# Banded attention, two routed expert layers and a decayed linear memory

A Trainium2 kernel in raw Bass, and a series of changes to it. Each change is traced through the code, then its result is given.

The kernel gives each engine its own instruction stream in one block, and semaphores order the engines and many steps within one engine. After a batch's attention, vector places tokens in expert regions, gpsimd scatters their rows to HBM, and `tile_table` lists the tiles of 256 rows to process. Runtime loops walk those tiles in pairs, through `over_tiles` on every engine but tensor, which writes out its own: sync loads `xg`, tensor transposes it and multiplies it by weights split into `w_hi` and `w_lo`, scalar applies Gelu or Silu, and vector and scalar split the hidden values into `h_hi` and `h_lo` for the second product. Layer 1 also multiplies the Silu output by a second projection into `hid`. Buffers with a `par` index alternate between tiles, while `act_out` and, in layer 1, `hid` are single and are reused by every tile under `act_done`, `gated`, `gated_high` and `split_done`.

## The inputs

The reference program's inputs, by name, type and shape:

~~~text
L0_attn_x: float32 [8, 512, 128]
L0_attn_w_qkv: float32 [384, 128]
L0_attn_w_out: float32 [128, 128]
L0_attn_gamma: float32 [128]
L0_attn_beta: float32 [128]
L0_ffn_keys: float32 [16, 128]
L0_ffn_w1: float32 [16, 512, 128]
L0_ffn_b1: float32 [16, 512]
L0_ffn_w2: float32 [16, 128, 512]
L0_ffn_b2: float32 [16, 128]
L0_ffn_rw: float32 [16, 128]
L0_ffn_rb: float32 [16]
L1_attn_W_write: float32 [128, 128]
L1_attn_W_read: float32 [128, 128]
L1_attn_decay: float32 []
L1_attn_log_alpha: float32 []
L1_ffn_Wr: float32 [128, 8]
L1_ffn_Wg: float32 [8, 128, 512]
L1_ffn_Wu: float32 [8, 128, 512]
L1_ffn_Wd: float32 [8, 512, 128]
~~~

## The kernel

This version passes the check below. Parts that the changes do not touch are left out, as marked.

~~~python
from contextlib import ExitStack
import concourse.bass as bass
from concourse import mybir
F32 = mybir.dt.float32
BF16 = mybir.dt.bfloat16
U32 = mybir.dt.uint32
I32 = mybir.dt.int32
ALU = mybir.AluOpType
ACT = mybir.ActivationFunctionType
AX = mybir.AxisListType.X
P = 128
D = 128
B, L = 8, 512
T = L // P
NT = B * T
H, HD = 16, 8
HALF = 16
G = 4
WIN = [0, 96, 192, 288, 384]
QLO = [0, 112, 208, 304, 400, 512]
NW = len(WIN)
NQ = [QLO[w + 1] - QLO[w] for w in range(NW)]
V1 = HD + 1
EPS = 1e-5
NEG = -1.0e30
TILE = 256
S2 = TILE // P
HID = 512
NC_H = HID // P
CH = 512
E0, K0 = 16, 4
E1, K1 = 8, 2
REGION = B * L + TILE
W_COLS = 2 * E0 * HID + 3 * E1 * HID
CHUNKS = W_COLS // CH
CPB = CHUNKS // B
W1_AT, W2_AT = 0, E0 * HID
WG_AT = 2 * E0 * HID
WU_AT = WG_AT + E1 * HID
WD_AT = WU_AT + E1 * HID
SCALE = float(HD) ** -0.5
DEPTH_SCALE = 12.0 ** -0.5
DVE_STEPS = 26
STACK_BANK = [1, 1, 0, 1, 1, 0, 1, 0]
DVE_STEPS_1 = 21
DVE_STEPS_2 = 4
C_IDENT, C_NEG, C_IOTA, C_BASE, C_NHALF, C_ROW, C_STEP = 0, 128, 130, 146, 162, 166, 167
C_NMAT, C_CAUSAL = 183, 183 + L
C_EVEN = C_CAUSAL + L
C_COLS = C_EVEN + 1
CB_IDENT, CB_TRI, CB_ONES, CB_BAND, CB_SEL = 0, 128, 256, 384, 896
CB_COLS = CB_SEL + H * P
# ... lines 53 to 55 left out
PAIRS = max_tiles(E0, K0) // 2
class Chain:
    def __init__(self, eng, sem, base=0):
        self.eng, self.sem, self.base, self.n = eng, sem, base, 0
    def link(self, ins):
        ins.then_inc(self.sem, 1)
        self.n += 1
        self.eng.wait_ge(self.sem, self.base + self.n)
        return ins
    def mark(self, ins):
        ins.then_inc(self.sem, 1)
        self.n += 1
        return self.n
    def wait(self, n):
        self.eng.wait_ge(self.sem, self.base + n)
def bc(ap, axis, n):
    ap = ap.unsqueeze(axis)
    shape = list(ap.shape)
    shape[axis] = n
    return ap.to_broadcast(shape)
def program(nc, x_in, w_all, wq_s, wk_s, wv_t, wo_t, gamma, beta, keys_t, rw_t, rb, b1, b2,
            w_write, w_read_t, decay, log_alpha, wr, const, const_b, out):
    ctx = ExitStack()
    with ctx:
        scope = ctx
        def sb(name, shape, dt=F32):
            return scope.enter_context(nc.sbuf_tensor(name, shape, dt))
        def pb(name):
            return ctx.enter_context(nc.psum_tensor(name, [P, 512], F32))
        def sem(name):
            return ctx.enter_context(nc.semaphore(name))
        cf = sb("cf", [P, C_COLS])
        cb = sb("cb", [P, CB_COLS], BF16)
        ident = cf[:, C_IDENT:C_IDENT + P]
# ... lines 90 to 231 left out
        xs = [nc.dram_tensor(f"xs{n}", [experts[n] * REGION, D], F32).ap() for n in range(2)]
        ys = [nc.dram_tensor(f"ys{n}", [(tiles[n] + 2) * TILE, D], F32).ap() for n in range(2)]
# ... lines 234 to 248 left out
        def pair_of(name):
            return [sem(name + "0"), sem(name + "1")]
# ... lines 251 to 264 left out
        x_tiles = x_in.rearrange("b (t p) d -> p (b t) d", p=P)
        def tile_rounds(j, par):
            return 8 * (j - par)
        def more_pairs(eng, n):
            return eng.value_load(table[0:1, 2 * PAIRS + 2:2 * PAIRS + 3], min_val=B * L * top[n] // (2 * TILE) - 1,
                                  max_val=tiles[n] // 2 - 1)
        def experts_of(eng, n, p, count):
# ... lines 272 to 276 left out
            return values
        def over_tiles(eng, n, tile, ch=None, steps=0, use=True):
            more = more_pairs(eng, n)
            last_tile = 2 * more + 1
            def one(j, par, first, last, e_before, e):
                if ch:
                    ch.base, ch.n = steps * j, 0
                tile(j, par, first, last, e_before, e)
                assert not ch or ch.n == steps, ch.n
            def load(p, count):
                return experts_of(eng, n, p, count) if use else (None,) * count
            one(0, 0, True, False, None, load(0, 1)[0])
            with eng.Fori(0, more) as p:
                e0, e1, e2 = load(p, 3)
                one(2 * p + 1, 1, False, False, e0, e1)
                one(2 * p + 2, 0, False, False, e1, e2)
            e0, e1 = load(more, 2)
            one(last_tile, 1, False, True, e0, e1)
            return last_tile, e1
# ... lines 296 to 315 left out
        LOADS, LOADS_ACT, LOADS_LATER = 11, 4, 5
        def apart(eng):
            eng.nop(nofuse=True)
        block = ctx.enter_context(nc.Block())
        @block.sync
        def _(sp):
            for dst, src in [(xres[:, 0:T, :], x_tiles[:, 0:T, :]), (cf[:, 0:C_NMAT], const[:, 0:C_NMAT]),
# ... lines 323 to 325 left out
                             (dec[:, 0:1], decay.to_broadcast([P, 1])),
                             (dec[:, 1:2], log_alpha.to_broadcast([P, 1]))]:
                sp.dma_start(dst, src).then_inc(loaded, 16)
            for dst, src in [(xres[:, T:NT, :], x_tiles[:, T:NT, :]), (wo[:, :], wo_t), (b1_sb[:, :], b1),
                             (wr_sb[:, :], wr), (cf[:, C_NMAT:C_COLS], const[:, C_NMAT:C_COLS])]:
                sp.dma_start(dst, src).then_inc(loaded_later, 16)
            for k in range(2):
                sp.dma_start(w_raw[:, k, :], w_all[:, k * CH:(k + 1) * CH]).then_inc(raw_in[k], 16)
            with sp.Fori(1, CHUNKS // 2) as c:
                for k in range(2):
                    sp.wait_ge(lo_done, 2 * c + k - 1)
                    sp.dma_start(w_raw[:, k, :], w_all[:, bass.ds((2 * c + k) * CH, CH)]).then_inc(raw_in[k], 16)
            def fill_tails(n):
                sp.wait_ge(tails_ready[n], 1)
                for e in range(experts[n]):
                    row = sp.value_load(tails[0:1, e:e + 1], min_val=e * REGION, max_val=e * REGION + B * L)
                    sp.dma_start(xs[n][bass.ds(row, TILE), :].rearrange("(p s) d -> p (s d)", s=S2),
                                 zeros[:, :]).then_inc(tails_stored[n], 16)
                sp.wait_ge(tails_stored[n], 16 * experts[n])
                for par in range(2):
                    sp.wait_ge((scattered, scattered1)[n][par], 8 * B * T * top[n])
            def expert_tiles(n):
                def load(j, par):
                    row = sp.value_load(table[0:1, bass.ds(j, 1)], min_val=0, max_val=experts[n] * REGION - TILE)
                    sp.dma_start(xg[:, par, :, :].rearrange("p s d -> p (s d)"),
                                 xs[n][bass.ds(row, TILE), :].rearrange("(p s) d -> p (s d)", s=S2)
                                 ).then_inc(xg_loaded[n][par], 16)
                def tile(j, par, first, last, e_before, e):
                    if not last:
                        sp.wait_ge(g_turned[n], j + 1)
                        load(j + 2, par)
                sp.wait_ge(table_kept[n], 1)
                load(0, 0)
                load(1, 1)
                over_tiles(sp, n, tile, use=False)
                with sp.Fori(more_pairs(sp, n) + 1, tiles[n] // 2 + 1) as p:
                    for par in range(2):
                        sp.dma_start(ys[n][bass.ds((2 * p + par) * TILE, TILE), :].rearrange("(p s) d -> p (s d)", s=S2),
                                     zeros[:, :]).then_inc(slot_settled[n], 16)
            sp.wait_ge(x1_ready, B)
            sp.dma_start(b2_sb[:, :, :].rearrange("p e d -> p (e d)"), b2.to_broadcast([P, E0 * D])).then_inc(loaded, 16)
            fill_tails(0)
            expert_tiles(0)
            fill_tails(1)
            expert_tiles(1)
            for b in range(B):
                sp.wait_ge(out_ready, b + 1)
                sp.dma_start(out[b].rearrange("(t p) d -> p t d", p=P), ow[:, b % 2, :, :]).then_inc(o_stored[b % 2], 16)
            for par in range(2):
                sp.wait_ge(o_stored[par], 8 * B)
        @block.gpsimd
        def _(pool):
# ... lines 378 to 390 left out
            def low_of(win, w, g):
                pool.wait_ge(exp_done, G * win + g + 1)
                width = 4 * NQ[w]
                pool.tensor_tensor(prob_lo[:, g, 0:width], prob[:, g % 2, 0:width], prob_hi[:, g, 0:width],
                                   ALU.subtract).then_inc(low_odd, 1)
            def body(b, i, par, prev, nxt, nxt2):
                done = 0
# ... lines 398 to 422 left out
            def keep(n, b, par):
                pool.wait_ge(x1_ready, B * n + b + 1)
                apart(pool)
                pool.tensor_copy(xres[:, bass.ds(b * T, T), :], x1w[:, par, :, :]).then_inc(x1_kept, 1)
            def scatter(n, par, t, ks):
                for k in ks:
                    at = t * top[n] + k
                    pool.indirect_dma_start(
                        out=xs[n][:, :], out_offset=bass.IndirectOffsetOnAxis(sidx[:, par, at:at + 1], 0),
                        in_=x1w[:, par, t, :], in_offset=None).then_inc((scattered, scattered1)[n][par], 16)
            def send(n, b, par):
                pool.wait_ge(slots_ready[n], b + 1)
                apart(pool)
                for t in range(T):
                    scatter(n, par, t, range(top[n]))
# ... lines 438 to 443 left out
            def gather_rows(n, b, par):
                k_n = top[n]
                apart(pool)
                pool.tensor_copy(gidx[:, par, 0:T * k_n].rearrange("p (t k) -> p t k", t=T),
                                 gres[n][:, bass.ds(b * T, T), :]).then_inc(pool_step, 1)
                pool.wait_ge(pool_step, B * n + b + 1)
                apart(pool)
            def fetch(n, par, lo, hi):
                k_n = top[n]
                for at in range(lo, hi):
                    pool.indirect_dma_start(
                        out=gat[:, par, at // k_n, at % k_n, :], out_offset=None, in_=ys[n][:, :],
                        in_offset=bass.IndirectOffsetOnAxis(gidx[:, par, at:at + 1], 0)).then_inc(gathered[n][par], 16)
            def linear_body(b, i, par, nxt, nxt2):
                if nxt2:
# ... lines 459 to 474 left out
            def store_tiles(n):
                def rows(j):
                    return ys[n][bass.ds(j * TILE, TILE), :].rearrange("(p s) d -> p (s d)", s=S2)
                def tile(j, par, first, last, e_before, e):
                    pool.wait_ge(y_done[n], j + 1)
                    apart(pool)
                    pool.dma_start(rows(j), ysb[:, par, :, :].rearrange("p s d -> p (s d)")).then_inc(y_stored[n][par], 16)
                    pool.sem_inc(slot_settled[n], 16)
                pool.wait_ge(table_kept[n], 1)
                over_tiles(pool, n, tile, use=False)
            def outputs_stored(n):
                more = more_pairs(pool, n)
                for par in range(2):
                    pool.wait_ge(y_stored[n][par], 16 * more + 16)
                pool.wait_ge(slot_settled[n], 16 * (tiles[n] + 2))
                pool.wait_ge(xg_loaded[n][0], 16 * more + 32)
                pool.wait_ge(rows_ready[n], 1)
            rstd_of(0)
            rstd_of(1)
            over_attention(pool, body)
            pool.wait_ge(slots_ready[0], B - 1)
            for t in range(T):
                if t == 2:
                    rstd_of_y(B)
                scatter(0, 0, t, range(K0))
            send(0, B - 1, 1)
            keep(0, B - 2, 0)
            keep(0, B - 1, 1)
            store_tiles(0)
            outputs_stored(0)
            apart(pool)
            pool.memset(x2_t[:, 0:1], 0.0).then_inc(init_done, 1)
            gather(0, 0, 0)
            gather_rows(0, 1, 1)
            fetch(0, 1, 0, 8)
            rstd_of_y(B + 1)
            fetch(0, 1, 8, T * K0)
            over_batches(pool, linear_body)
            store_tiles(1)
            outputs_stored(1)
            gather(1, 0, 0)
            over_batches(pool, final_body)
        @block.vector
        def _(dve):
            ch = Chain(dve, dve_step)
            dve.wait_ge(loaded, 16 * LOADS)
            dve.wait_ge(init_done, 1)
            dve.tensor_tensor(keys2[:, :], keys_sb[:, 0, :], keys_sb[:, 0, :], ALU.mult).then_inc(keys_ready, 1)
            dve.scalar_tensor_tensor(out=g_route[:, :], in0=keys_sb[:, 0, :], scalar=2.0, in1=keys_sb[:, 1, :],
                                     op0=ALU.mult, op1=ALU.add)
            dve.wait_ge(routes_ready, 1)
            ch.link(dve.tensor_tensor(c_route[:, :], rb_sb[:, :], rt_lg[:, 0, :], ALU.subtract))
            def stats(src, st, m, v, ready):
                for t in range(T):
                    ins = dve.bn_stats(st[:, t, :], src(t))
# ... lines 530 to 533 left out
                ch.link(ins)
                dve.tensor_scalar(v[:, :], m[:, :, 1], EPS, None, ALU.add).then_inc(ready, 1)
            def prep_stats(b):
                stats(lambda t: xres[:, b * T + t, :], stat, mv, ve, var_ready)
# ... lines 538 to 544 left out
            def prep_stack(b, par, j):
                dve.wait_ge(half_ready, 2 * G * b + j + 1)
                dst = (qst if j < G else kst)[:, par, j % G, :]
                dve.scalar_tensor_tensor(out=dst, in0=hi16[:, j % 2, :], scalar=neg_low[:, j // G:j // G + 1],
                                         in1=proj[STACK_BANK[j]][:, :], op0=ALU.mult,
                                         op1=ALU.add).then_inc(stack_ready, 1)
            def value_low(b, par):
                for part, (bank, ws) in enumerate(((proj[1], range(0, 4)), (proj[0], range(4, 5)))):
# ... lines 553 to 563 left out
            def prob_low(win, w, g):
                dve.wait_ge(exp_done, G * win + g + 1)
                width = 4 * NQ[w]
                dve.tensor_tensor(prob_lo[:, g, 0:width], prob[:, g % 2, 0:width], prob_hi[:, g, 0:width],
                                  ALU.subtract).then_inc(low_even, 1)
            def split_max(win):
                dve.wait_ge(nm_ready, win + 1)
                ch.link(dve.tensor_copy(nm_t[0:H, :], nm_ps))
                dve.tensor_tensor(nm_t[32:32 + H, :], nm_ps, nm_t[0:H, :], ALU.subtract).then_inc(nm_split, 1)
            def divide(win, beside=None):
                dve.wait_ge(av_ready, win + 1)
# ... lines 575 to 609 left out
            def take_ranks(n, b, ranks):
                e_n = experts[n]
                dve.wait_ge(rank_ready[n], b + 1)
                dve.tensor_tensor(r2[:, :, 0:e_n], ranks[:, :, 0:e_n], bc(base_e[:, 0:e_n], 1, T),
                                  ALU.add).then_inc(rank_used[n], 1)
            def weigh(n, b):
                e_n, k_n = experts[n], top[n]
                dve.wait_ge(mask_ready[n], b + 1)
                ch.link(dve.tensor_reduce(msum[:, 0:e_n], mask[:, :, 0:e_n].rearrange("p t e -> p e t"), AX.X, ALU.add))
                dve.wait_ge(e_ready[n], b + 1)
                ch.link(dve.tensor_reduce(ssum[:, :], etop[:, :, 0:k_n], AX.X, ALU.add))
                ch.link(dve.reciprocal(rsum[:, :], ssum[:, :]))
                if n == 1:
                    ch.link(dve.tensor_scalar(rsum[:, :], rsum[:, :], DEPTH_SCALE, None, ALU.mult))
                dve.tensor_tensor(wres[:, bass.ds(b * T, T), 0:k_n], etop[:, :, 0:k_n], bc(rsum[:, :], 2, k_n), ALU.mult)
            def place(n, b, par):
                e_n, k_n = experts[n], top[n]
                oh = oneh[:, :, 0:k_n, 0:e_n]
                dve.wait_ge(rank_used[n], b + 1)
                ch.link(dve.tensor_tensor(carry[n][:, :], carry[n][:, :], msum[:, 0:e_n], ALU.add))
                dve.tensor_copy(carry_b[n][:, :], carry[n][:, :]).then_inc(carry_ready[n], 1)
                for k in range(k_n):
                    ins = dve.tensor_tensor(pr[:, :, k, 0:e_n], oh[:, :, k, :], r2[:, :, 0:e_n], ALU.mult)
                ch.link(ins)
                ch.link(dve.tensor_reduce(slf[:, 0:T * k_n].rearrange("p (t k) -> p t k", t=T),
                                          pr[:, :, 0:k_n, 0:e_n], AX.X, ALU.add))
                dve.tensor_copy(sidx[:, par, 0:T * k_n], slf[:, 0:T * k_n]).then_inc(slots_ready[n], 1)
                dve.tensor_copy(eres[n][:, bass.ds(b * T, T), :], idf[:, :, 0:k_n])
                ch.link(dve.tensor_copy(sres[n][:, bass.ds(b * T, T), :],
                                        slf[:, 0:T * k_n].rearrange("p (t k) -> p t k", t=T)))
            def tile_table(n):
                e_n = experts[n]
                dve.wait_ge(cnt_ready[n], 1)
                ch.link(dve.tensor_copy(cnt[:, 0:e_n], xbank[:, 0:e_n]))
                dve.tensor_tensor(tails[0:1, 0:e_n], cnt[0:1, 0:e_n], base_e[0:1, 0:e_n], ALU.add).then_inc(tails_ready[n], 1)
                ch.link(dve.tensor_tensor(over[:, 0:e_n, :], cnt[:, 0:e_n].unsqueeze(2).to_broadcast([P, e_n, E0]),
                                          bc(steps, 1, e_n), ALU.is_gt))
                ch.link(dve.tensor_reduce(ntile[:, 0:e_n], over[:, 0:e_n, :], AX.X, ALU.add))
                ch.link(dve.tensor_tensor_scan(ntile_sum[:, 0:e_n], ones_f[:, 0:e_n], ntile[:, 0:e_n], 0.0, ALU.mult, ALU.add))
                ch.link(dve.tensor_scalar(past[:, 0:e_n], ntile_sum[:, 0:e_n], row_no, None, ALU.is_le))
                ch.link(dve.tensor_tensor(past_n[:, 0:e_n], past[:, 0:e_n], ntile[:, 0:e_n], ALU.mult))
                dve.tensor_reduce(tile_e[:, 0:1], past[:, 0:e_n], AX.X, ALU.add)
                ch.link(dve.tensor_reduce(tile_e[:, 1:2], past_n[:, 0:e_n], AX.X, ALU.add))
                dve.tensor_tensor(tile_e[:, 2:3], row_no, tile_e[:, 1:2], ALU.subtract)
                ch.link(dve.tensor_scalar(tile_e[:, 3:4], tile_e[:, 0:1], e_n - 0.5, None, ALU.is_lt))
                ch.link(dve.tensor_scalar(tile_e[:, 2:3], tile_e[:, 2:3], float(TILE), None, ALU.mult))
                ch.link(dve.scalar_tensor_tensor(out=tile_e[:, 2:3], in0=tile_e[:, 0:1], scalar=float(REGION),
                                                 in1=tile_e[:, 2:3], op0=ALU.mult, op1=ALU.add))
                dve.tensor_tensor(tile_e[:, 4:5], tile_e[:, 0:1], tile_e[:, 3:4], ALU.mult)
                dve.tensor_tensor(tile_e[:, 5:6], tile_e[:, 2:3], tile_e[:, 3:4], ALU.mult).then_inc(table_ready[n], 1)
                ch.link(dve.tensor_tensor(shift[:, 0:e_n], ntile_sum[:, 0:e_n], ntile[:, 0:e_n], ALU.subtract))
                ch.link(dve.tensor_scalar(shift[:, 0:e_n], shift[:, 0:e_n], float(TILE), None, ALU.mult))
                ch.link(dve.tensor_tensor(shift[:, 0:e_n], shift[:, 0:e_n], base_e[:, 0:e_n], ALU.subtract))
                dve.wait_ge(table_turned[n], 1)
                in_pairs = xbank[0:1, 0:P].rearrange("o (p two) -> o p two", two=2)
                dve.tensor_copy(quads[0:1, :, 0:2], in_pairs[:, 0:PAIRS, :])
                dve.tensor_copy(quads[0:1, :, 2:4], in_pairs[:, 1:PAIRS + 1, :])
                dve.tensor_copy(table[0:1, 0:2 * PAIRS + 2], xbank[0:1, P:P + 2 * PAIRS + 2])
                dve.tensor_copy(table[0:1, 2 * PAIRS + 2:2 * PAIRS + 3], xbank[0:1, 2 * P:2 * P + 1]).then_inc(table_kept[n], 1)
            def expert_tiles(n):
                ch = Chain(dve, tile_step[n])
                def lo_of(j, par):
                    dve.wait_ge(xhi_done[n], j + 1)
                    dve.tensor_tensor(xt_lo[:, par, :], xt_bank[:, 0:TILE], xt_hi[:, par, :],
                                      ALU.subtract).then_inc(xlo_done[n], 1)
                def split(j, par, half, src):
                    c = slice(2 * half, 2 * half + 2)
                    ch.link(dve.tensor_copy(h_hi[:, par, c, :], src[:, c, :]))
                    dve.tensor_tensor(h_lo[:, par, c, :], src[:, c, :], h_hi[:, par, c, :],
                                      ALU.subtract).then_inc(split_done[n], 1)
                def take_out(j, par, e):
                    dve.wait_ge(yp_ready[n], j + 1)
                    dve.wait_ge(y_stored[n][par], tile_rounds(j, par))
                    src = y_bank[par][:, 0:S2 * D].rearrange("p (s d) -> p s d", s=S2)
                    dve.tensor_tensor(ysb[:, par, :, :], src, b2_sb[:, bass.ds(e, 1), :].to_broadcast([P, S2, D]),
                                      ALU.add).then_inc(y_done[n], 1)
                def tile(j, par, first, last, e_before, e):
                    if not last:
                        lo_of(j + 1, 1 - par)
                    if n == 0:
                        for half in range(2):
                            dve.wait_ge(act_done[n], 2 * j + half + 1)
                            split(j, par, half, act_out)
                    else:
                        dve.wait_ge(split_done[n], 2 * j)
                        for c in range(NC_H):
                            dve.wait_ge(act_done[n], NC_H * j + c + 1)
                            dve.tensor_tensor(hid[:, c, :], act_out[:, c, :], h_bank[c][:, TILE:2 * TILE],
                                              ALU.mult).then_inc(gated, 1)
                        for half in range(2):
                            c = slice(2 * half, 2 * half + 2)
                            dve.wait_ge(gated_high, 2 * j + half + 1)
                            dve.tensor_tensor(h_lo[:, par, c, :], hid[:, c, :], h_hi[:, par, c, :],
                                              ALU.subtract).then_inc(split_done[n], 1)
                    if n == 0 and not first:
                        take_out(j - 1, 1 - par, e_before)
                dve.wait_ge(table_kept[n], 1)
                lo_of(0, 0)
                last_tile, e = over_tiles(dve, n, tile, ch, 2 if n == 0 else 0, use=n == 0)
                if n == 0:
                    take_out(last_tile, 1, e)
                else:
                    dve.wait_ge(split_done[n], 2 * last_tile + 2)
                    apart(dve)
            def output_rows(n):
                e_n, m = experts[n], NT * top[n]
                sel_e = choice[:, 0:m, 0:e_n]
                ch.link(dve.tensor_tensor(sel_e, bc(iota_e[:, 0:e_n], 1, m),
                                          bc(eres[n][:, :, :].rearrange("p t k -> p (t k)"), 2, e_n), ALU.is_equal))
                ch.link(dve.tensor_tensor(sel_e, sel_e, bc(shift[:, 0:e_n], 1, m), ALU.mult))
                rows = eres[n][:, :, :].rearrange("p t k -> p (t k)")
                ch.link(dve.tensor_reduce(rows, sel_e, AX.X, ALU.add))
                ch.link(dve.tensor_tensor(rows, rows, sres[n][:, :, :].rearrange("p t k -> p (t k)"), ALU.add))
                dve.tensor_copy(gres[n][:, :, :].rearrange("p t k -> p (t k)"), rows).then_inc(rows_ready[n], 1)
            def combine(n, b, count, par, ks):
                k_n = top[n]
# ... lines 726 to 752 left out
            def linear_body(b, i, par, nxt, nxt2):
# ... lines 754 to 756 left out
                for e in range(T):
# ... lines 758 to 760 left out
                    dve.tensor_tensor(pm[:, e, 0:L - e * P], ws_bank[e % 2][:, 0:L - e * P],
                                      decay_m[:, 0:L - e * P], ALU.mult).then_inc(decayed, 1)
                more((2, 3))
                if nxt:
                    y_stats()
                dve.wait_ge(reads_ready, b + 1)
                dve.scalar_tensor_tensor(out=y3[:, :, :].rearrange("p t d -> p (t d)"),
                                         in0=x2w[:, :, :].rearrange("p t d -> p (t d)"), scalar=2.0,
                                         in1=r_bank[:, :], op0=ALU.mult, op1=ALU.add).then_inc(y3_ready, 1)
                dve.wait_ge(y3_ready, b + 1)
                stats(lambda t: y3[:, t, :], stat3, mv3, ve3, var3_ready)
# ... lines 772 to 876 left out
            divide(B * NW - 1, lambda: take_ranks(0, B - 2, rk_ps))
            weigh(0, B - 2)
            place(0, B - 2, 0)
            residual(B - 1)
            residual_stats(B - 1)
            normalise(B - 1, B // 2 - 1, 1)
            take_logits(0, B - 1)
            choose(0)
            mark(0)
            weigh(0, B - 1)
            take_ranks(0, B - 1, rk_ps)
            place(0, B - 1, 1)
            tile_table(0)
            output_rows(0)
            expert_tiles(0)
            dve.wait_ge(expd_ready, 1)
            dve.tensor_tensor(decay_m[:, :], decay_m[:, :], causal, ALU.mult).then_inc(decay_ready, 1)
            dve.wait_ge(decay_ready, 1)
            combine(0, 0, 1, 0, range(K0))
            y_stats()
            x2_apply(0)
            over_batches(dve, counted(linear_body, DVE_STEPS_1))
            tile_table(1)
            output_rows(1)
            expert_tiles(1)
            dve.wait_ge(x1_kept, 2 * B)
            over_batches(dve, counted(final_body, DVE_STEPS_2))
        @block.scalar
        def _(act):
            for dst, src in [(wqs[:, :], wq_s), (wks[:, :], wk_s), (cb[:, :], const_b), (wv[:, :], wv_t)]:
                act.dma_start(dst, src).then_inc(loaded_act, 16)
            act.wait_ge(loaded, 16 * LOADS)
            def prep(b):
                act.wait_ge(xhat_turned, b + 1)
                nc.scalar.activation(xn_t[:, :], proj[0][:, :], ACT.Identity, bias=gb[:, 1:2],
                                     scale=gb[:, 0:1]).then_inc(xn_ready, 1)
            def half(b, j):
                act.wait_ge(proj_ready, 2 * G * b + j + 1)
                nc.scalar.copy(hi16[:, j % 2, :], proj[STACK_BANK[j]][:, :]).then_inc(half_ready, 1)
            def values(b, par):
                act.wait_ge(v_ready, 2 * b + 1)
# ... lines 918 to 924 left out
            def keep_turned(win, w):
                lo, hi = QLO[w], QLO[w + 1]
                act.wait_ge(ao_turned, win + 1)
                nc.scalar.copy(ao_t[:, lo:hi], ao_ps[:, 0:NQ[w]]).then_inc(ao_copied, 1)
            def probs(win, w, g):
                act.wait_ge(st_ready, G * win + g + 1)
# ... lines 931 to 936 left out
            def copy_x1(b):
                act.wait_ge(x1_turned, b + 1)
                nc.scalar.copy(x1_t, proj[0][:, :]).then_inc(x1_copied, 1)
            def body(b, i, par, prev, nxt, nxt2):
                done = 0
# ... lines 942 to 969 left out
                                       w_raw[:, (par * CPB + k) % 2, :]).then_inc(hi_done, 1)
                        done = k + 1
            def route(n, b):
                act.wait_ge(d_ready[n], b + 1)
                nc.scalar.activation(etop[:, :, 0:top[n]], dtop[:, :, 0:top[n]], ACT.Exp).then_inc(e_ready[n], 1)
            def expert_tiles(n):
                def hi_of(j, par):
                    act.wait_ge(g_turned[n], j + 1)
                    nc.scalar.copy(xt_hi[:, par, :], xt_bank[:, 0:TILE]).then_inc(xhi_done[n], 1)
                def tile(j, par, first, last, e_before, e):
                    if not last:
                        hi_of(j + 1, 1 - par)
                    if n == 0:
                        act.wait_ge(split_done[n], 2 * j)
                    else:
                        act.wait_ge(gated, NC_H * j)
                    for c in range(NC_H):
                        if n == 0:
                            if c % 2 == 0:
                                act.wait_ge(h_ready[n], 2 * j + c // 2 + 1)
                            ins = nc.scalar.activation(
                                act_out[:, c, :], h_bank[2 * par + c // 2][:, (c % 2) * TILE:(c % 2 + 1) * TILE],
                                ACT.Gelu, bias=b1_sb[:, bass.ds(e * NC_H + c, 1)])
                            if c % 2 == 1:
                                ins.then_inc(act_done[n], 1)
                        else:
                            act.wait_ge(h_ready[n], NC_H * j + c + 1)
                            nc.scalar.activation(act_out[:, c, :], h_bank[c][:, 0:TILE],
                                                 ACT.Silu).then_inc(act_done[n], 1)
                    if n == 1:
                        for half in range(2):
                            c = slice(2 * half, 2 * half + 2)
                            act.wait_ge(gated, NC_H * j + 2 * half + 2)
                            nc.scalar.copy(h_hi[:, par, c, :], hid[:, c, :]).then_inc(gated_high, 1)
                        if not first:
                            take_out(j - 1, 1 - par)
                def take_out(j, par):
                    act.wait_ge(yp_ready[n], j + 1)
                    act.wait_ge(y_stored[n][par], tile_rounds(j, par))
                    nc.scalar.copy(ysb[:, par, :, :], y_bank[par][:, 0:S2 * D].rearrange("p (s d) -> p s d", s=S2)
                                   ).then_inc(y_done[n], 1)
                act.wait_ge(table_kept[n], 1)
                hi_of(0, 0)
                last_tile, _ = over_tiles(act, n, tile, use=n == 0)
                if n == 1:
                    take_out(last_tile, 1)
            def keep_x2_turned(b):
                act.wait_ge(x2_turned, b + 1)
                nc.scalar.copy(x2_t[:, 1:L + 1], proj[1][:, :]).then_inc(x2_copied, 1)
            def linear_body(b, i, par, nxt, nxt2):
                act.wait_ge(vv_ready, b + 1)
                nc.scalar.copy(vv[:, :, :].rearrange("p t d -> p (t d)"), v_bank[:, :]).then_inc(vv_copied, 1)
                if nxt:
                    keep_x2_turned(b + 1)
                act.wait_ge(x1_turned, B + b + 1)
                nc.scalar.copy(x1_t, xbank[:, :]).then_inc(x1_copied, 1)
                nc.scalar.copy(xres[:, bass.ds(b * T, T), :], x1w[:, par, :, :]).then_inc(x1_kept, 1)
                route(1, b)
            nc.scalar.activation(dexp[:, :], dec[:, 0:1], ACT.Exp, scale=-1.0).then_inc(gamma_ready, 1)
            nc.scalar.activation(alpha[:, :], dec[:, 1:2], ACT.Exp).then_inc(gamma_ready, 1)
            act.wait_ge(gamma_ready, 2)
            nc.scalar.activation(dlog[:, :], dexp[:, :], ACT.Ln, bias=1.0).then_inc(dlog_ready, 1)
            act.wait_ge(wc_ready, 1)
            nc.scalar.activation(wc[:, :], avbank[:, 0:D], ACT.Identity, scale=alpha[:, 0:1])
            act.wait_ge(init_done, 1)
            prep(0)
            for j in range(2 * G):
                half(0, j)
            values(0, 0)
            over_attention(act, body)
            keep_turned(B * NW - 1, NW - 1)
            copy_x1(B - 1)
            route(0, B - 1)
            expert_tiles(0)
            act.wait_ge(dlog_ready, 1)
            act.wait_ge(init_done, 2)
            act.wait_ge(loaded_later, 16 * LOADS_LATER)
            nc.scalar.activation(decay_m[:, :], nmat, ACT.Exp, scale=dlog[:, 0:1]).then_inc(expd_ready, 1)
            keep_x2_turned(0)
            over_batches(act, linear_body)
            expert_tiles(1)
        @block.tensor
        def _(pe):
            pe.wait_ge(loaded, 16 * LOADS)
            pe.wait_ge(keys_ready, 1)
            pe.wait_ge(init_done, 1)
# ... lines 1056 to 1062 left out
            def stacks(b, j):
                if j >= 1:
                    pe.wait_ge(stack_ready, 2 * G * b + max(j - 1, 1) + (j == 4))
                src = (wqs if j < G else wks)[:, (j % G) * P:(j % G + 1) * P]
                pe.matmul(proj[STACK_BANK[j]][:, :], src, xn_t[:, :], start=True, stop=True).then_inc(proj_ready, 1)
            def values(b):
                pe.wait_ge(stack_ready, 2 * G * b + 7)
# ... lines 1070 to 1074 left out
                pe.matmul(proj[0][:, 0:P], xn_t[:, WIN[4]:WIN[4] + P], wv[:, :], start=True,
                          stop=True).then_inc(v_ready, 1)
            def scores(win, w, par, g, first=False):
                if not first or g >= 2:
                    pe.wait_ge(max_done, G * win + g - 1)
# ... lines 1080 to 1187 left out
            def turn_x1(count, par, bank):
                pe.wait_ge(x1_ready, count)
                for t in range(T):
                    ins = pe.transpose(bank[:, t * P:(t + 1) * P], x1w[:, par, t, :], ident)
                ins.then_inc(x1_turned, 1)
            def logits(n, b, dst):
                pe.wait_ge(x1_copied, B * n + b + 1)
                for t in range(T):
                    ins = pe.matmul(dst[:, t, 0:experts[n]], x1_t[:, t * P:(t + 1) * P], (g_route, wr_sb)[n][:, :],
                                    start=True, stop=True)
                ins.then_inc(lg_ready[n], 1)
            def ranks(n, b, dst):
                e_n = experts[n]
                pe.wait_ge(mask_ready[n], b + 1)
                if not (type(b) is int and b == 0):
                    pe.wait_ge(carry_ready[n], b)
                dst, mk = dst[:, :, 0:e_n], mask[:, :, 0:e_n]
                pe.matmul(dst, tri, mk, start=True, stop=True)
                for t in range(T - 1):
                    pe.matmul(dst[:, t + 1:T, :], ones_b, bc(mk[:, t, :], 1, T - 1 - t), start=False,
                              stop=True, skip_group_check=True)
                pe.matmul(dst, ones_b, bc(carry_b[n][:, :], 1, T), start=False, stop=True,
                          skip_group_check=True).then_inc(rank_ready[n], 1)
            def tile_table(n):
                pe.wait_ge(carry_ready[n], B)
                pe.wait_ge(rank_used[n], B)
                pe.matmul(xbank[:, 0:experts[n]], ones_b, carry_b[n][:, :], start=True, stop=True).then_inc(cnt_ready[n], 1)
                pe.wait_ge(table_ready[n], 1)
                for c in range(2):
                    pe.transpose(xbank[0:1, c * P:(c + 1) * P], tile_e[:, 4 + c:5 + c], ident)
                ins = pe.matmul(xbank[0:1, 2 * P:2 * P + 1], tile_e[:, 3:4], even, start=True, stop=True)
                ins.then_inc(table_turned[n], 1)
                pe.wait_ge(table_kept[n], 1)
            def expert_tiles(n):
                def turn_rows(j, par):
                    pe.wait_ge(xg_loaded[n][par], 8 * (j - par) + 16)
                    pe.wait_ge(xlo_done[n], j)
                    for k in range(S2):
                        ins = pe.transpose(xt_bank[:, k * P:(k + 1) * P], xg[:, par, k, :], ident)
                    ins.then_inc(g_turned[n], 1)
                def hidden_chunk(dst, w_at, e, c, par):
                    at = e * HID + (w_at + c * P)
                    w_h, w_l = w_hi[:, bass.ds(at, P)], w_lo[:, bass.ds(at, P)]
                    pe.matmul(dst, w_h, xt_hi[:, par, :], start=True, stop=False)
                    pe.matmul(dst, w_h, xt_lo[:, par, :], start=False, stop=False)
                    return pe.matmul(dst, w_l, xt_hi[:, par, :], start=False, stop=True)
                def outputs(j, par, e):
                    pe.wait_ge(y_done[n], j)
                    for half in range(2):
                        pe.wait_ge(split_done[n], 2 * j + half + 1)
                        for k in range(S2):
                            dst, rows = y_bank[par][:, k * D:(k + 1) * D], slice(k * P, (k + 1) * P)
                            for c in (2 * half, 2 * half + 1):
                                at = e * HID + ((W2_AT, WD_AT)[n] + c * D)
                                w_h, w_l = w_hi[:, bass.ds(at, D)], w_lo[:, bass.ds(at, D)]
                                for m, (x, w) in enumerate(((h_hi, w_h), (h_hi, w_l), (h_lo, w_h))):
                                    ins = pe.matmul(dst, x[:, par, c, rows], w, start=(c == 0 and m == 0 and k == 0),
                                                    stop=True, skip_group_check=True)
                    ins.then_inc(yp_ready[n], 1)
                def hidden(j, par, e):
                    pe.wait_ge(xlo_done[n], j + 1)
                    for c in range(NC_H):
                        if n == 0:
                            ins = hidden_chunk(h_bank[2 * par + c // 2][:, (c % 2) * TILE:(c % 2 + 1) * TILE], W1_AT, e, c, par)
                            if c % 2 == 1:
                                ins.then_inc(h_ready[n], 1)
                        else:
                            if not (type(j) is int and j == 0):
                                pe.wait_ge(gated, NC_H * j - NC_H + c + 1)
                            hidden_chunk(h_bank[c][:, 0:TILE], WG_AT, e, c, par)
                            hidden_chunk(h_bank[c][:, TILE:2 * TILE], WU_AT, e, c, par).then_inc(h_ready[n], 1)
                more = more_pairs(pe, n)
                e0, e1 = experts_of(pe, n, 0, 2)
                turn_rows(0, 0)
                turn_rows(1, 1)
                hidden(0, 0, e0)
                turn_rows(2, 0)
                hidden(1, 1, e1)
                with pe.Fori(0, more) as p:
                    e0, e1, e2, e3 = experts_of(pe, n, p, 4)
                    outputs(2 * p, 0, e0)
                    turn_rows(2 * p + 3, 1)
                    hidden(2 * p + 2, 0, e2)
                    outputs(2 * p + 1, 1, e1)
                    turn_rows(2 * p + 4, 0)
                    hidden(2 * p + 3, 1, e3)
                e0, e1 = experts_of(pe, n, more, 2)
                outputs(2 * more, 0, e0)
                outputs(2 * more + 1, 1, e1)
            def turn_x2(b):
                pe.wait_ge(x2_ready, b + 1)
                for t in range(T):
                    ins = pe.transpose(proj[1][:, t * P:(t + 1) * P], x2w[:, t, :], ident)
                ins.then_inc(x2_turned, 1)
# ... lines 1282 to 1313 left out
                scores(0, 0, 0, g, first=True)
            pe.wait_ge(loaded_later, 16 * LOADS_LATER)
            over_attention(pe, body)
            last_of = (B * NW - 1, NW - 1, 1)
            weighted(*last_of, 2)
            weighted(*last_of, 3)
            ranks(0, B - 2, rk_ps)
            turn_out(B * NW - 1)
            project_out(B - 1)
            turn_x1(B, 1, proj[0])
            logits(0, B - 1, lg_ps)
            ranks(0, B - 1, rk_ps)
            tile_table(0)
            expert_tiles(0)
            turn_x2(0)
            over_batches(pe, linear_body)
            tile_table(1)
            expert_tiles(1)
def constants():
    import numpy as np
    row = np.arange(P)
    cf = np.zeros((P, C_COLS), np.float32)
    cf[:, C_IDENT:C_IDENT + P] = np.eye(P)
    part = row % 32 // HD
    cf[:, C_NEG] = -1.0 * (part >= 2)
# ... lines 1339 to 1352 left out
    cb[:, CB_BAND:CB_BAND + 4 * P] = np.tile(np.where(abs(row[:, None] - row[None, :]) <= HALF, 0, NEG), 4)
# ... lines 1354 to 1358 left out
def kernel(**inputs):
# ... lines 1360 to 1397 left out
    args = [nc.dram_tensor(k, v.shape, mybir.dt.from_np(v.dtype), kind="ExternalInput").ap()
            for k, v in arrays.items()]
    out = nc.dram_tensor("out", (B, L, D), F32, kind="ExternalOutput").ap()
# ... lines 1401 to 1403 left out
~~~

## The check

Each version is built for the chip and then run in the instruction-level simulator with its race detector on. The run must end, and the outputs must be finite and agree with the reference within bounds. A version can fail by a data race (a PSUM bank conflict among them), a semaphore race, a deadlock, NaN or inf, wrong values, a read of memory that it has not written, or a refusal by the build. The simulator fills memory that was never written with NaN and refuses most reads of bytes that still belong to an earlier tile.

## Change 1, to the kernel above

~~~diff
--- before.py
+++ after.py
@@ -979,10 +979,7 @@
                 def tile(j, par, first, last, e_before, e):
                     if not last:
                         hi_of(j + 1, 1 - par)
-                    if n == 0:
-                        act.wait_ge(split_done[n], 2 * j)
-                    else:
-                        act.wait_ge(gated, NC_H * j)
+                    act.wait_ge(split_done[n], 2 * j)
                     for c in range(NC_H):
                         if n == 0:
                             if c % 2 == 0:
~~~

In `expert_tiles` on the scalar engine, the wait at the head of each tile becomes `split_done[n]` at `2 * j` for both layers, where layer 1 waited on `gated` at `NC_H * j`. Two things are to be checked: whether `split_done[1]` at `2 * j` implies every read of `act_out` by the previous tile is finished, and whether that count is reachable from `gated_high` increments already issued.

In layer 1 `act_out` is read by vector's four products into `hid[:, c, :]`, each adding one to `gated`. Scalar copies a half of `hid` into `h_hi` only after `act.wait_ge(gated, NC_H * j + 2 * half + 2)`; for half 1 of tile j - 1 that is 4(j - 1) + 4 = 4j. The copy raises `gated_high`, vector's subtraction of that half waits on it, and the subtraction's completion brings `split_done[1]` to 2j. A count of 2j therefore lies behind `gated` at 4j, so all four reads are finished before tile j's Silu writes `act_out`. At j = 0 the wait asks for 0.

By the head of tile j scalar has issued 2j copies that raise `gated_high`, and the last subtraction of tile j - 1 asks for 2(j - 1) + 2 = 2j. Vector's earlier waits on scalar in that tile, `act_done` up to 4j and `xhi_done` at j + 1, are served by scalar instructions of tile j - 1 or before, `hi_of(j, ...)` among them. Nothing behind the new wait is needed to open it, so no circle forms.

Verdict: it passes the check.

Result: the version passed the check.

## Change 2, to the kernel above

This one passes the check and is taken as given; some later changes start from it.

~~~diff
--- before.py
+++ after.py
@@ -74,7 +74,7 @@
     shape[axis] = n
     return ap.to_broadcast(shape)
 def program(nc, x_in, w_all, wq_s, wk_s, wv_t, wo_t, gamma, beta, keys_t, rw_t, rb, b1, b2,
-            w_write, w_read_t, decay, log_alpha, wr, const, const_b, out):
+            w_write, w_read_t, decay, log_alpha, wr, const, const_b, out, stop=9):
     ctx = ExitStack()
     with ctx:
         scope = ctx
@@ -500,6 +500,8 @@
             send(0, B - 1, 1)
             keep(0, B - 2, 0)
             keep(0, B - 1, 1)
+            if stop == 1:
+                return
             store_tiles(0)
             outputs_stored(0)
             apart(pool)
~~~

## Change 3, on top of change 2

This one passes the check and is taken as given; a later change starts from it.

~~~diff
--- before.py
+++ after.py
@@ -335,6 +335,13 @@
                 for k in range(2):
                     sp.wait_ge(lo_done, 2 * c + k - 1)
                     sp.dma_start(w_raw[:, k, :], w_all[:, bass.ds((2 * c + k) * CH, CH)]).then_inc(raw_in[k], 16)
+            if stop == 1:
+                sp.wait_ge(x1_kept, B)
+                sp.wait_ge(scattered[0], 16 * 16 * B // 2)
+                sp.wait_ge(scattered[1], 16 * 16 * B // 2)
+                sp.dma_start(out.rearrange("b (t p) d -> p (b t) d", p=P), xres[:, :, :]).then_inc(stored, 16)
+                sp.wait_ge(stored, 16)
+                return
             def fill_tails(n):
                 sp.wait_ge(tails_ready[n], 1)
                 for e in range(experts[n]):
@@ -888,6 +895,8 @@
             weigh(0, B - 1)
             take_ranks(0, B - 1, rk_ps)
             place(0, B - 1, 1)
+            if stop == 1:
+                return
             tile_table(0)
             output_rows(0)
             expert_tiles(0)
@@ -1042,6 +1051,8 @@
             keep_turned(B * NW - 1, NW - 1)
             copy_x1(B - 1)
             route(0, B - 1)
+            if stop == 1:
+                return
             expert_tiles(0)
             act.wait_ge(dlog_ready, 1)
             act.wait_ge(init_done, 2)
@@ -1325,6 +1336,8 @@
             turn_x1(B, 1, proj[0])
             logits(0, B - 1, lg_ps)
             ranks(0, B - 1, rk_ps)
+            if stop == 1:
+                return
             tile_table(0)
             expert_tiles(0)
             turn_x2(0)
~~~

## Change 4, on top of change 2

~~~diff
--- before.py
+++ after.py
@@ -500,8 +500,6 @@
             send(0, B - 1, 1)
             keep(0, B - 2, 0)
             keep(0, B - 1, 1)
-            if stop == 1:
-                return
             store_tiles(0)
             outputs_stored(0)
             apart(pool)
@@ -693,7 +691,6 @@
                             dve.wait_ge(act_done[n], 2 * j + half + 1)
                             split(j, par, half, act_out)
                     else:
-                        dve.wait_ge(split_done[n], 2 * j)
                         for c in range(NC_H):
                             dve.wait_ge(act_done[n], NC_H * j + c + 1)
                             dve.tensor_tensor(hid[:, c, :], act_out[:, c, :], h_bank[c][:, TILE:2 * TILE],
@@ -710,9 +707,6 @@
                 last_tile, e = over_tiles(dve, n, tile, ch, 2 if n == 0 else 0, use=n == 0)
                 if n == 0:
                     take_out(last_tile, 1, e)
-                else:
-                    dve.wait_ge(split_done[n], 2 * last_tile + 2)
-                    apart(dve)
             def output_rows(n):
                 e_n, m = experts[n], NT * top[n]
                 sel_e = choice[:, 0:m, 0:e_n]
@@ -888,6 +882,8 @@
             weigh(0, B - 1)
             take_ranks(0, B - 1, rk_ps)
             place(0, B - 1, 1)
+            if stop == 1:
+                return
             tile_table(0)
             output_rows(0)
             expert_tiles(0)
@@ -1042,6 +1038,8 @@
             keep_turned(B * NW - 1, NW - 1)
             copy_x1(B - 1)
             route(0, B - 1)
+            if stop == 1:
+                return
             expert_tiles(0)
             act.wait_ge(dlog_ready, 1)
             act.wait_ge(init_done, 2)
@@ -1325,6 +1323,8 @@
             turn_x1(B, 1, proj[0])
             logits(0, B - 1, lg_ps)
             ranks(0, B - 1, rk_ps)
+            if stop == 1:
+                return
             tile_table(0)
             expert_tiles(0)
             turn_x2(0)
~~~

The change moves the `stop == 1` return from gpsimd to the vector, scalar and tensor blocks, and removes the vector engine's two layer-1 waits on `split_done` with the trailing `apart(dve)`. Two things are to be checked: whether each tile's writes of `hid` stay ordered after the previous tile's `h_lo` subtractions read it, and whether the last `h_lo` subtractions stay ordered before conflicting accesses in `final_body`.

In layer 1 vector writes `hid` by four products per tile and reads it by two subtractions, which raise only `split_done[1]`. The products of tile j now wait on `act_done` alone. Behind it, scalar waits on `gated` at 4j and tensor's `hidden` on `gated` at `NC_H * j - NC_H + c + 1`; both counts come from products that precede tile j - 1's subtractions. `lo_of(j + 1)` leads back to `lo_of(j)`, ahead of them too, and through tensor's order to `outputs(j - 2)`, whose `split_done` count ends at tile j - 2. Tensor's `outputs(j - 1)` does wait on `split_done`, but it stands after `hidden(j)`.

So at j = 1 the product of chunk 0 overwrites `hid` with no semaphore behind tile 0's first subtraction, a data race. What is shown broken is the checker's rule: the stale reads that the Trainium skill's VectorE page measured on one engine are of a read after a write, and this is a write after a read.

The last subtractions lose their closing wait too, and `x1_kept` counts copies by gpsimd and by scalar, which issues its own before its `expert_tiles(1)`. That point comes after every tile, so `hid` is met first.

Verdict: it fails with a data race.

Result: the version failed with a data race.

~~~text
RaceCondition: Single-core race (core 0)
WRITE(hid) without proper synchronization with prior op READ(hid) which is DVE instruction #2085, but this WRITE is only synchronized with DVE instructions through #2084.
Prior Instruction I-5293 : DVE TensorTensor wait:S[gated_high]>=1 out=[dt.bfloat16@h_lo_set:[[2048, 128], [1, 512]]] in=[dt.float32@hid_set:[[1024, 128], [1, 512]], dt.bfloat16@h_hi_set:[[2048, 128], [1, 512]]] op=AluOpType.subtract  update:S[split_done1]++1
Current Instruction I-5314 : DVE TensorTensor wait:S[act_done1]>=R[DVE_tmp_5311] out=[dt.float32@hid_set:[[1024, 128], [1, 256]]] in=[dt.float32@act_out_set:[[1024, 128], [1, 256]], dt.float32@s0_set+256:[[512, 128], [1, 256]]] op=AluOpType.mult  update:S[gated]++1
~~~

## Change 5, on top of change 3

~~~diff
--- before.py
+++ after.py
@@ -690,36 +690,31 @@
                     dve.wait_ge(yp_ready[n], j + 1)
                     dve.wait_ge(y_stored[n][par], tile_rounds(j, par))
                     src = y_bank[par][:, 0:S2 * D].rearrange("p (s d) -> p s d", s=S2)
-                    dve.tensor_tensor(ysb[:, par, :, :], src, b2_sb[:, bass.ds(e, 1), :].to_broadcast([P, S2, D]),
-                                      ALU.add).then_inc(y_done[n], 1)
+                    if n == 0:
+                        ins = dve.tensor_tensor(ysb[:, par, :, :], src,
+                                                b2_sb[:, bass.ds(e, 1), :].to_broadcast([P, S2, D]), ALU.add)
+                    else:
+                        ins = dve.tensor_copy(ysb[:, par, :, :], src)
+                    ins.then_inc(y_done[n], 1)
                 def tile(j, par, first, last, e_before, e):
                     if not last:
                         lo_of(j + 1, 1 - par)
-                    if n == 0:
-                        for half in range(2):
+                    for half in range(2):
+                        if n == 0:
                             dve.wait_ge(act_done[n], 2 * j + half + 1)
                             split(j, par, half, act_out)
-                    else:
-                        dve.wait_ge(split_done[n], 2 * j)
-                        for c in range(NC_H):
-                            dve.wait_ge(act_done[n], NC_H * j + c + 1)
-                            dve.tensor_tensor(hid[:, c, :], act_out[:, c, :], h_bank[c][:, TILE:2 * TILE],
-                                              ALU.mult).then_inc(gated, 1)
-                        for half in range(2):
-                            c = slice(2 * half, 2 * half + 2)
-                            dve.wait_ge(gated_high, 2 * j + half + 1)
-                            dve.tensor_tensor(h_lo[:, par, c, :], hid[:, c, :], h_hi[:, par, c, :],
-                                              ALU.subtract).then_inc(split_done[n], 1)
-                    if n == 0 and not first:
+                        else:
+                            for c in range(2 * half, 2 * half + 2):
+                                dve.wait_ge(act_done[n], NC_H * j + c + 1)
+                                ins = dve.tensor_tensor(hid[:, c, :], act_out[:, c, :], h_bank[c][:, TILE:2 * TILE], ALU.mult)
+                                ch.link(ins)
+                            split(j, par, half, hid)
+                    if not first:
                         take_out(j - 1, 1 - par, e_before)
                 dve.wait_ge(table_kept[n], 1)
                 lo_of(0, 0)
-                last_tile, e = over_tiles(dve, n, tile, ch, 2 if n == 0 else 0, use=n == 0)
-                if n == 0:
-                    take_out(last_tile, 1, e)
-                else:
-                    dve.wait_ge(split_done[n], 2 * last_tile + 2)
-                    apart(dve)
+                last_tile, e = over_tiles(dve, n, tile, ch, 2 if n == 0 else 6, use=n == 0)
+                take_out(last_tile, 1, e)
             def output_rows(n):
                 e_n, m = experts[n], NT * top[n]
                 sel_e = choice[:, 0:m, 0:e_n]
@@ -990,10 +985,7 @@
                 def tile(j, par, first, last, e_before, e):
                     if not last:
                         hi_of(j + 1, 1 - par)
-                    if n == 0:
-                        act.wait_ge(split_done[n], 2 * j)
-                    else:
-                        act.wait_ge(gated, NC_H * j)
+                    act.wait_ge(split_done[n], 2 * j)
                     for c in range(NC_H):
                         if n == 0:
                             if c % 2 == 0:
@@ -1007,23 +999,9 @@
                             act.wait_ge(h_ready[n], NC_H * j + c + 1)
                             nc.scalar.activation(act_out[:, c, :], h_bank[c][:, 0:TILE],
                                                  ACT.Silu).then_inc(act_done[n], 1)
-                    if n == 1:
-                        for half in range(2):
-                            c = slice(2 * half, 2 * half + 2)
-                            act.wait_ge(gated, NC_H * j + 2 * half + 2)
-                            nc.scalar.copy(h_hi[:, par, c, :], hid[:, c, :]).then_inc(gated_high, 1)
-                        if not first:
-                            take_out(j - 1, 1 - par)
-                def take_out(j, par):
-                    act.wait_ge(yp_ready[n], j + 1)
-                    act.wait_ge(y_stored[n][par], tile_rounds(j, par))
-                    nc.scalar.copy(ysb[:, par, :, :], y_bank[par][:, 0:S2 * D].rearrange("p (s d) -> p s d", s=S2)
-                                   ).then_inc(y_done[n], 1)
                 act.wait_ge(table_kept[n], 1)
                 hi_of(0, 0)
-                last_tile, _ = over_tiles(act, n, tile, use=n == 0)
-                if n == 1:
-                    take_out(last_tile, 1)
+                over_tiles(act, n, tile, use=n == 0)
             def keep_x2_turned(b):
                 act.wait_ge(x2_turned, b + 1)
                 nc.scalar.copy(x2_t[:, 1:L + 1], proj[1][:, :]).then_inc(x2_copied, 1)
@@ -1266,7 +1244,7 @@
                                 ins.then_inc(h_ready[n], 1)
                         else:
                             if not (type(j) is int and j == 0):
-                                pe.wait_ge(gated, NC_H * j - NC_H + c + 1)
+                                pe.wait_ge(split_done[n], 2 * j - 1 + c // 2)
                             hidden_chunk(h_bank[c][:, 0:TILE], WG_AT, e, c, par)
                             hidden_chunk(h_bank[c][:, TILE:2 * TILE], WU_AT, e, c, par).then_inc(h_ready[n], 1)
                 more = more_pairs(pe, n)
~~~

For layer 1 the change moves the `h_hi` copy and `take_out` from the scalar to the vector engine, chains the `hid` products, and replaces `gated` waits with `split_done`. Two things are to be checked: whether `split_done` at `2 * j - 1 + c // 2` covers all reads of `h_bank[c]` before `hidden` overwrites it, and whether six `ch` links per tile match `tile_step[1]` and order `hid`.

`h_bank[c]` is read in tile j - 1 by scalar's Silu and by vector's product for chunk c. The product waits on `act_done`, so the Silu is done, and `ch.link` waits for the product itself. `split(j, par, half, hid)` follows: a linked copy to `h_hi`, then the subtraction, which for half c // 2 brings `split_done[1]` to 2(j - 1) + c // 2 + 1 = 2j - 1 + c // 2. That is tensor's new count, so both reads are over. It needs nothing that tensor issues after `hidden` of tile j - 1, which tensor has already issued.

Each layer-1 tile makes four product links and two copy links, six in all. `ch.base, ch.n = steps * j, 0` with steps = 6 starts tile j at 6j, and the assertion demands six. The links put products before copies and copies before subtractions. The unlinked subtractions are covered across tiles: scalar waits on `split_done[n]` at `2 * j` before the Silu whose `act_done` admits the next write of `hid`. After the last tile, `take_out` waits on `yp_ready`, which tensor raises only after `split_done` reaches 2 * last_tile + 2.

Verdict: it passes the check.

Result: the version passed the check.
